# A change to a kernel

A Trainium2 kernel in Tile for eight cores. Each change is traced through the code before it is run; then its result is given, and at the end why.

## The reference

~~~python
import numpy as np
import jax
import jax.numpy as jnp
def _softmax(x, axis=-1):
    return jax.nn.softmax(x, axis=axis)
def _gelu(x):
    return jax.nn.gelu(x, approximate=True)
def _silu(x):
    return jax.nn.silu(x)
def _sigmoid(x):
    return jax.nn.sigmoid(x)
def _layernorm(x, axis=-1, eps=1e-05):
    m = jnp.mean(x, axis=axis, keepdims=True)
    v = jnp.var(x, axis=axis, keepdims=True)
    return (x - m) / jnp.sqrt(v + eps)
def _scatter_add(tgt, idx, src, axis=0):
    return tgt.at[idx].add(src)
def _segment_sum(src, seg, n):
    return jax.ops.segment_sum(src, seg, n)
kernel_name = 'mk_flamingo_gated_d1_seqx_r8_10fcb5'
def setup_float32(seed: int=0):
    np.random.seed(seed)
    _w = jnp.asarray
    def _rec_inputs():
        import jax
        import jax.numpy as jnp
        _rk = jax.random.key(0)
        x = -0.0002928 + 1 * jax.random.normal(jax.random.fold_in(_rk, 1), (16, 128, 128), jnp.float32)
        _lenS = 128 - jax.random.randint(jax.random.fold_in(_rk, 7), (16,), 0, max(1, 128 // 4) + 1, jnp.int32)
        _lenS2 = 128 - jax.random.randint(jax.random.fold_in(_rk, 8), (16,), 0, max(1, 128 // 4) + 1, jnp.int32)
        _ctx_1024P = jax.random.normal(jax.random.fold_in(_rk, 11), (16, 16, 128), jnp.float32)
        _ctx_1024c = jax.random.dirichlet(jax.random.fold_in(_rk, 511), 0.3 * jnp.ones((16,), jnp.float32), (16, 128))
        _ctx_1024t = jnp.einsum('bsk,bkd->bsd', _ctx_1024c, _ctx_1024P)
        _ctx_1024t = _ctx_1024t * jax.lax.rsqrt(jnp.mean(jnp.square(_ctx_1024t)) + 1e-12) * 0.953939
        ctx_1024 = -1.39393e-06 + 0.999914 * (_ctx_1024t + 0.3 * jax.random.normal(jax.random.fold_in(_rk, 611), (16, 128, 128), jnp.float32))
        _g = jax.random.normal(jax.random.fold_in(_rk, 9001), (2, 1), jnp.float32)
        _g = jnp.sign(_g) * jnp.maximum(jnp.abs(_g), 1.0) + (_g == 0) * 1.0
        g_xattn = _g[0]
        g_ffn = _g[1]
        return (x, ctx_1024, g_xattn, g_ffn)
    x, ctx_1024, g_xattn, g_ffn = _rec_inputs()
    def _L0_xattn_setup():
        import jax, jax.numpy as jnp
        import numpy as np
        B, T, D, H = (2, 256, 128, 16)
        DH = D // H
        key = jax.random.key(0)
        ks = jax.random.split(key, 11)
        s = 1.0 / np.sqrt(D)
        return {'q': jax.random.normal(ks[0], (B, T, D), jnp.float32), 'k': jax.random.normal(ks[1], (B, T, D), jnp.float32), 'v': jax.random.normal(ks[2], (B, T, D), jnp.float32), 'wq_w': jax.random.normal(ks[3], (D, D), jnp.float32) * s, 'wq_b': jnp.zeros((D,), jnp.float32), 'wk_w': jax.random.normal(ks[4], (D, D), jnp.float32) * s, 'wk_b': jnp.zeros((D,), jnp.float32), 'wv_w': jax.random.normal(ks[5], (D, D), jnp.float32) * s, 'wv_b': jnp.zeros((D,), jnp.float32), 'wo_w': jax.random.normal(ks[6], (D, D), jnp.float32) * s, 'wo_b': jnp.zeros((D,), jnp.float32)}
    _L0_xattn_all = _L0_xattn_setup()
    _L0_xattn_in = {k: v for k, v in _L0_xattn_all.items() if k in ('wq_w', 'wq_b', 'wk_w', 'wk_b', 'wv_w', 'wv_b', 'wo_w', 'wo_b')}
    del _L0_xattn_all
    def _L0_ffn_setup():
        import jax, jax.numpy as jnp
        import numpy as np
        B, S, D, H, E = (4, 256, 128, 512, 8)
        key = jax.random.key(0)
        ks = jax.random.split(key, 8)
        s_d = 1.0 / np.sqrt(D)
        s_h = 1.0 / np.sqrt(H)
        return {'x': jax.random.normal(ks[0], (B, S, D), dtype=jnp.float32), 'gate_w': jax.random.uniform(ks[1], (E, D), jnp.float32, -s_d, s_d), 'gate_b': jax.random.uniform(ks[2], (E,), jnp.float32, -s_d, s_d), 'w1': jax.random.uniform(ks[3], (E, H, D), jnp.float32, -s_d, s_d), 'b1': jax.random.uniform(ks[4], (E, H), jnp.float32, -s_d, s_d), 'w2': jax.random.uniform(ks[5], (E, D, H), jnp.float32, -s_h, s_h), 'b2': jax.random.uniform(ks[6], (E, D), jnp.float32, -s_h, s_h)}
    _L0_ffn_all = _L0_ffn_setup()
    _L0_ffn_in = {k: v for k, v in _L0_ffn_all.items() if k in ('gate_w', 'gate_b', 'w1', 'b1', 'w2', 'b2')}
    del _L0_ffn_all
    return {'x': x, 'ctx_1024': ctx_1024, 'g_xattn': g_xattn, 'g_ffn': g_ffn, 'L0_xattn_wq_w': _L0_xattn_in['wq_w'], 'L0_xattn_wq_b': _L0_xattn_in['wq_b'], 'L0_xattn_wk_w': _L0_xattn_in['wk_w'], 'L0_xattn_wk_b': _L0_xattn_in['wk_b'], 'L0_xattn_wv_w': _L0_xattn_in['wv_w'], 'L0_xattn_wv_b': _L0_xattn_in['wv_b'], 'L0_xattn_wo_w': _L0_xattn_in['wo_w'], 'L0_xattn_wo_b': _L0_xattn_in['wo_b'], 'L0_ffn_gate_w': _L0_ffn_in['gate_w'], 'L0_ffn_gate_b': _L0_ffn_in['gate_b'], 'L0_ffn_w1': _L0_ffn_in['w1'], 'L0_ffn_b1': _L0_ffn_in['b1'], 'L0_ffn_w2': _L0_ffn_in['w2'], 'L0_ffn_b2': _L0_ffn_in['b2']}
def reference_float32(x, ctx_1024, g_xattn, g_ffn, L0_xattn_wq_w, L0_xattn_wq_b, L0_xattn_wk_w, L0_xattn_wk_b, L0_xattn_wv_w, L0_xattn_wv_b, L0_xattn_wo_w, L0_xattn_wo_b, L0_ffn_gate_w, L0_ffn_gate_b, L0_ffn_w1, L0_ffn_b1, L0_ffn_w2, L0_ffn_b2):
    import jax
    import jax.numpy as jnp
    def _L0_xattn_ref(q, k, v, wq_w, wq_b, wk_w, wk_b, wv_w, wv_b, wo_w, wo_b):
        import jax, jax.numpy as jnp
        import numpy as np
        B, T, D, H = (2, 256, 128, 16)
        DH = D // H
        b, t, d = q.shape
        wq = (q @ wq_w.T + wq_b).reshape(b, t, H, DH)
        wk = (k @ wk_w.T + wk_b).reshape(b, t, H, DH)
        wv = (v @ wv_w.T + wv_b).reshape(b, t, H, DH)
        scores = jnp.einsum('bthd,bshd->bhts', wq, wk) / jnp.sqrt(jnp.float32(DH))
        probs = jax.nn.softmax(scores, axis=-1)
        attn = jnp.einsum('bhts,bshd->bthd', probs, wv)
        attn = attn.reshape(b, t, d)
        return attn @ wo_w.T + wo_b
    def _L0_ffn_ref(x, gate_w, gate_b, w1, b1, w2, b2):
        import jax, jax.numpy as jnp
        import numpy as np
        B, S, D, H, E = (4, 256, 128, 512, 8)
        b, s, d = x.shape
        xf = x.reshape(-1, d)
        logits = xf @ gate_w.T + gate_b
        top1 = jnp.argmax(logits, axis=-1)
        out = jnp.zeros_like(xf)
        n_experts = w1.shape[0]
        for e in range(n_experts):
            h = jax.nn.relu(xf @ w1[e].T + b1[e])
            y = h @ w2[e].T + b2[e]
            out = out + jnp.where((top1 == e)[:, None], y, jnp.zeros((), y.dtype))
        return out.reshape(b, s, d)
    x = x + jnp.tanh(g_xattn[0]) * _L0_xattn_ref(_layernorm(x, axis=-1), ctx_1024, ctx_1024, L0_xattn_wq_w, L0_xattn_wq_b, L0_xattn_wk_w, L0_xattn_wk_b, L0_xattn_wv_w, L0_xattn_wv_b, L0_xattn_wo_w, L0_xattn_wo_b)
    x = x + jnp.tanh(g_ffn[0]) * _L0_ffn_ref(_layernorm(x, axis=-1), L0_ffn_gate_w, L0_ffn_gate_b, L0_ffn_w1, L0_ffn_b1, L0_ffn_w2, L0_ffn_b2)
    return x
_drawn_inputs = setup_float32
def setup_float32(seed=0):
    import zlib
    import numpy as np
    out = dict(_drawn_inputs(seed))
    spreads = {'L0_xattn_wq_b': (0.0, 0.1),
     'L0_xattn_wk_b': (0.0, 0.8),
     'L0_xattn_wv_b': (0.0, 0.1),
     'L0_xattn_wo_b': (0.0, 0.1)}
    factors = {'L0_ffn_b1': 3.234}
    for name, (base, spread) in spreads.items():
        noise = np.random.default_rng([zlib.crc32(name.encode()), seed]).standard_normal(out[name].shape)
        drawn = base * np.exp(spread * noise) if base else spread * noise
        out[name] = jnp.asarray(drawn.astype(out[name].dtype))
    for name, factor in factors.items():
        out[name] = (out[name] * factor).astype(out[name].dtype)
    return out
def setup_inputs():
    return {k: jnp.asarray(v).astype(jnp.bfloat16) for k, v in setup_float32(0).items()}
def reference(**inputs):
    out = reference_float32(**{k: v.astype(jnp.float32) for k, v in inputs.items()})
    return jax.tree.map(lambda v: v.astype(jnp.bfloat16), out)
~~~

## The kernel

This version passes the check below. Lines that stand in the diff are not repeated here, as marked.

~~~python
import numpy as np
import concourse.bass as bass
import concourse.tile as tile
from concourse import mybir
from concourse.masks import make_identity
BF = mybir.dt.bfloat16
F32 = mybir.dt.float32
U32 = mybir.dt.uint32
ACT = mybir.ActivationFunctionType
OP = mybir.AluOpType
AX = mybir.AxisListType
GROUPS = [list(range(8))]
CORES = ("core_a", "core_b", "hbm")
EPS = 1e-5
def input_shard_spec():
    return {
        "x": (CORES, None, None),
        "ctx_1024": (CORES, None, None),
        "L0_ffn_w1": (CORES, None, None),
        "L0_ffn_w2": (CORES, None, None),
    }
def kernel(tc, ins, outs):
    nc = tc.nc
    ins = {k: v[:] for k, v in ins.items()}
    x, ctx = ins["x"], ins["ctx_1024"]
    out = outs[0][:]
    with (
        tc.sbuf_pool(name="const", bufs=1) as cp,
        tc.sbuf_pool(name="work", bufs=1) as wp,
# ... lines 30 to 40 stand in the diff
        wo_sb = wp.tile([128, 128], BF, name="wo_sb")
        w1_sb = wp.tile([128, 4, 128], BF, name="w1_sb")
        w2_sb = wp.tile([128, 512], BF, name="w2_sb")
        bq_r = cp.tile([1, 128], BF, name="bq_r")
        bk_r = cp.tile([1, 128], BF, name="bk_r")
        bv_r = cp.tile([1, 128], BF, name="bv_r")
        bo_r = cp.tile([1, 128], BF, name="bo_r")
# ... lines 48 to 102 stand in the diff
            nc.vector.tensor_scalar(out=e[:], in0=e[:], scalar1=1.0, scalar2=None, op0=OP.add)
            r = cp.tile([128, 1], F32, name="tr" + nm)
# ... lines 105 to 194 stand in the diff
        gsum = cp.tile([8, 1], F32, name="gsum")
        nc.vector.tensor_reduce(out=gsum[:], in_=gate_sb[:], axis=AX.X, op=OP.add)
        gmean = cp.tile([8, 1], F32, name="gmean")
        nc.vector.tensor_scalar(out=gmean[:], in0=gsum[:], scalar1=1.0 / 128, scalar2=None, op0=OP.mult)
        gc = cp.tile([8, 128], F32, name="gc")
        nc.vector.tensor_scalar(out=gc[:], in0=gate_sb[:], scalar1=gmean[:], scalar2=None, op0=OP.subtract)
# ... lines 201 to 321 stand in the diff
~~~

## The check

Each version is built for the chip and then run in the instruction-level simulator with its race detector on. The run must end, and the outputs must be finite and agree with the reference within bounds. A version can fail by a data race, a semaphore race, a deadlock, NaN or inf, wrong values, a read of memory that it has not written, or a refusal by the build. The simulator fills memory that was never written with NaN and refuses most reads of bytes that still belong to an earlier tile. Tile gives a tile its slot at its first write; tiles of one tag take their slots in the order in which the code first writes them, while other ready work may be reordered; a deadlock over slots is found when the kernel is built.

## Change 1, to the kernel above

~~~diff
--- before.py
+++ after.py
@@ -30,11 +30,11 @@
         tc.psum_pool(name="ps", bufs=1) as pp,
     ):
         nbank = [0]
-        def bank(shape, dt=F32, tag="ps", bufs=8, name=None):
+        def bank(shape, dt=F32, tag="m", bufs=2, name=None):
             nbank[0] += 1
             return pp.tile(shape, dt, tag=tag, bufs=bufs, name=name or f"b{nbank[0]}")
+        x_sb = wp.tile([128, 2, 128], BF, name="x_sb")
         ctx_sb = wp.tile([128, 2, 128], BF, name="ctx_sb")
-        x_sb = wp.tile([128, 2, 128], BF, name="x_sb")
         wk_sb = wp.tile([128, 128], BF, name="wk_sb")
         wq_sb = wp.tile([128, 128], BF, name="wq_sb")
         wv_sb = wp.tile([128, 128], BF, name="wv_sb")
@@ -48,55 +48,53 @@
         bo_c = cp.tile([128, 1], BF, name="bo_c")
         gate_sb = cp.tile([8, 128], BF, name="gate_sb")
         gb_r = cp.tile([128, 8], BF, name="gb_r")
-        b1_sb = cp.tile([8, 512], BF, name="b1_sb")
-        b2_sb = cp.tile([8, 128], BF, name="b2_sb")
+        b1_sb = cp.tile([128, 512], BF, name="b1_sb")
+        b2_sb = cp.tile([128, 128], BF, name="b2_sb")
         gx_b = cp.tile([128, 1], BF, name="gx_b")
         gf_b = cp.tile([128, 1], BF, name="gf_b")
         nc.sync.dma_start(out=x_sb[:], in_=x.rearrange("b t d -> t b d"))
         nc.scalar.dma_start(out=ctx_sb[:], in_=ctx.rearrange("b t d -> t b d"))
         nc.sync.dma_start(out=wq_sb[:], in_=ins["L0_xattn_wq_w"])
         nc.scalar.dma_start(out=wk_sb[:], in_=ins["L0_xattn_wk_w"])
-        nc.sync.dma_start(out=w1_sb[:], in_=ins["L0_ffn_w1"].rearrange("e (c h) d -> h (e c) d", c=4))
-        nc.gpsimd.dma_start(out=w2_sb[:], in_=ins["L0_ffn_w2"].rearrange("e d h -> d (e h)"))
         nc.scalar.dma_start(out=wv_sb[:], in_=ins["L0_xattn_wv_w"])
+        nc.scalar.preload_act_table_set("natural_log_exp_and_others")
+        ident = cp.tile([128, 128], BF, name="ident")
+        make_identity(nc, ident[:])
         nc.sync.dma_start(out=bq_r[:], in_=ins["L0_xattn_wq_b"].unsqueeze(0))
         nc.sync.dma_start(out=bk_r[:], in_=ins["L0_xattn_wk_b"].unsqueeze(0))
+        nc.sync.dma_start(out=w1_sb[:], in_=ins["L0_ffn_w1"].rearrange("e (c h) d -> h (e c) d", c=4))
+        nc.gpsimd.dma_start(out=gx_b[:], in_=ins["g_xattn"].unsqueeze(0).broadcast_to([128, 1]))
+        nc.gpsimd.dma_start(out=gate_sb[:], in_=ins["L0_ffn_gate_w"])
+        nc.sync.dma_start(out=w2_sb[:], in_=ins["L0_ffn_w2"].rearrange("e d h -> d (e h)"))
+        nc.sync.dma_start(out=wo_sb[:], in_=ins["L0_xattn_wo_w"])
         nc.sync.dma_start(out=bv_r[:], in_=ins["L0_xattn_wv_b"].unsqueeze(0))
-        nc.sync.dma_start(out=wo_sb[:], in_=ins["L0_xattn_wo_w"])
-        nc.gpsimd.dma_start(out=gate_sb[:], in_=ins["L0_ffn_gate_w"])
-        nc.gpsimd.dma_start(out=gx_b[:], in_=ins["g_xattn"].unsqueeze(0).broadcast_to([128, 1]))
+        nc.sync.dma_start(out=bo_r[:], in_=ins["L0_xattn_wo_b"].unsqueeze(0))
+        nc.gpsimd.dma_start(out=bo_c[:], in_=ins["L0_xattn_wo_b"].unsqueeze(1))
+        nc.gpsimd.dma_start(out=gb_r[:], in_=ins["L0_ffn_gate_b"].unsqueeze(0).broadcast_to([128, 8]))
         nc.gpsimd.dma_start(out=gf_b[:], in_=ins["g_ffn"].unsqueeze(0).broadcast_to([128, 1]))
-        nc.sync.dma_start(out=bo_r[:], in_=ins["L0_xattn_wo_b"].unsqueeze(0))
-        nc.sync.dma_start(out=bo_c[:], in_=ins["L0_xattn_wo_b"].unsqueeze(1))
-        nc.gpsimd.dma_start(out=gb_r[:], in_=ins["L0_ffn_gate_b"].unsqueeze(0).broadcast_to([128, 8]))
-        nc.sync.dma_start(out=b1_sb[:], in_=ins["L0_ffn_b1"])
-        nc.sync.dma_start(out=b2_sb[:], in_=ins["L0_ffn_b2"])
-        ident = cp.tile([128, 128], BF, name="ident")
-        make_identity(nc, ident[:])
+        nc.gpsimd.memset(b1_sb[:], 0.0)
+        nc.gpsimd.memset(b2_sb[:], 0.0)
+        nc.sync.dma_start(out=b1_sb[0:8, :], in_=ins["L0_ffn_b1"])
+        nc.sync.dma_start(out=b2_sb[0:8, :], in_=ins["L0_ffn_b2"])
         ones_r = cp.tile([1, 256], BF, name="ones_r")
         nc.vector.memset(ones_r[:], 1.0)
-        ones_s = cp.tile([128, 32], BF, name="ones_s")
-        nc.vector.memset(ones_s[:], 1.0)
-        mpad = cp.tile([128, 2, 4, 32], BF, name="mpad")
-        nc.vector.memset(mpad[:], 0.0)
+        eps_t = cp.tile([128, 1], F32, name="eps_t")
+        nc.vector.memset(eps_t[:], EPS)
+        mk = [cp.tile([128, 128], BF, name=f"mk{b}") for b in range(2)]
+        for b in range(2):
+            nc.vector.memset(mk[b][:], 0.0)
+        v = wp.tile([128, 2, 16, 9], BF, name="v")
+        nc.vector.memset(v[:, :, :, 8:9], 1.0)
         mask4 = cp.tile([128, 4], F32, name="mask4")
         nc.vector.tensor_reduce(
             out=mask4[:], in_=ident[:].rearrange("p (g j d) -> p j g d", g=4, j=4),
             axis=AX.XY, op=OP.add)
-        sel4 = cp.tile([128, 4], F32, name="sel4")
-        nc.vector.tensor_reduce(
-            out=sel4[:], in_=ident[:].rearrange("p (g r) -> p r g", g=4)[:, 0:4, :],
-            axis=AX.X, op=OP.add)
-        sel = cp.tile([128, 4, 128], BF, name="sel")
-        nc.gpsimd.tensor_copy(out=sel[:], in_=sel4[:].unsqueeze(2).broadcast_to([128, 4, 128]))
         eid = cp.tile([128, 8, 128], BF, name="eid")
         for e in range(8):
-            nc.gpsimd.tensor_scalar(out=eid[:, e, :], in0=ident[:], scalar1=float(e + 1), scalar2=None, op0=OP.mult)
+            nc.gpsimd.tensor_scalar(out=eid[:, e, :], in0=ident[:], scalar1=float(e + 1), scalar2=-1.0, op0=OP.mult, op1=OP.add)
         iota8 = cp.tile([128, 8], F32, name="iota8")
-        nc.gpsimd.iota(iota8[:], pattern=[[1, 8]], base=1, channel_multiplier=0,
+        nc.gpsimd.iota(iota8[:], pattern=[[1, 8]], base=0, channel_multiplier=0,
                        allow_small_or_imprecise_dtypes=True)
-        eps_t = cp.tile([128, 1], F32, name="eps_t")
-        nc.vector.memset(eps_t[:], EPS)
         def tanh_of(g, nm):
             e = cp.tile([128, 1], F32, name="te" + nm)
             nc.scalar.activation(out=e[:], in_=g, func=ACT.Exp, scale=2.0)
@@ -105,90 +103,106 @@
             nc.vector.reciprocal(out=r[:], in_=e[:])
             nc.vector.tensor_scalar(out=r[:], in0=r[:], scalar1=-2.0, scalar2=1.0, op0=OP.mult, op1=OP.add)
             return r
-        tgx = tanh_of(gx_b[:], "x")
-        tgf = tanh_of(gf_b[:], "f")
+        def transposed(src, dst, eng):
+            t = bank([128, 128], BF, tag="m")
+            nc.tensor.transpose(t[:], src, ident[:])
+            if eng is nc.scalar:
+                nc.scalar.copy(out=dst, in_=t[:])
+            else:
+                eng.tensor_copy(out=dst, in_=t[:])
+        def ln_stats(src, nm):
+            st = wp.tile([128, 6], F32, name="st" + nm)
+            mv = wp.tile([128, 2], F32, name="mv" + nm)
+            rs = wp.tile([128, 1], F32, name="rs" + nm)
+            ln = wp.tile([128, 1], F32, name="ln" + nm)
+            nc.vector.bn_stats(out=st[:], in_=src)
+            nc.vector.bn_aggr(out=mv[:], in_=st[:])
+            nc.scalar.activation(out=ln[:], in_=mv[:, 1:2], func=ACT.Ln, bias=eps_t[:])
+            nc.scalar.activation(out=rs[:], in_=ln[:], func=ACT.Exp, scale=-0.5)
+            return mv, rs
+        def ln_apply(src, dst, mv, rs):
+            nc.vector.tensor_scalar(out=dst, in0=src, scalar1=mv[:, 0:1], scalar2=rs[:], op0=OP.subtract, op1=OP.mult)
+        ctxT = wp.tile([128, 256], BF, name="ctxT")
+        xT = wp.tile([128, 256], BF, name="xT")
+        xn = wp.tile([128, 2, 128], BF, name="xn")
+        xnT = [wp.tile([128, 128], BF, name=f"xnT{b}") for b in range(2)]
+        wkT = wp.tile([128, 128], BF, name="wkT")
+        wqT = wp.tile([128, 128], BF, name="wqT")
+        wvT = wp.tile([128, 128], BF, name="wvT")
+        kT = wp.tile([128, 2, 128], BF, name="kT")
+        qm = [wp.tile([128, 4, 128], BF, name=f"qm{b}") for b in range(2)]
+        stats = [ln_stats(x_sb[:, b, :], f"1{b}") for b in range(2)]
+        t = bank([128, 2, 128], BF, tag="m")
+        for b in range(2):
+            nc.tensor.transpose(t[:, b, :], ctx_sb[:, b, :], ident[:])
+        nc.scalar.copy(out=ctxT[:], in_=t[:].rearrange("p b t -> p (b t)"))
+        transposed(wq_sb[:], wqT[:], nc.vector)
+        transposed(wk_sb[:], wkT[:], nc.scalar)
+        for b in range(2):
+            ln_apply(x_sb[:, b, :], xn[:, b, :], *stats[b])
+        for b in range(2):
+            transposed(xn[:, b, :], xnT[b][:], nc.vector)
+        kps = bank([128, 256], tag="m")
+        nc.tensor.matmul(kps[:], lhsT=bk_r[:], rhs=ones_r[:], start=True, stop=False)
+        nc.tensor.matmul(kps[:], lhsT=wkT[:], rhs=ctxT[:], start=False, stop=True)
+        nc.scalar.copy(out=kT[:].rearrange("p b t -> p (b t)"), in_=kps[:])
+        for b in range(2):
+            qps = bank([128, 128], tag="m")
+            nc.tensor.matmul(qps[:], lhsT=bq_r[:], rhs=ones_r[:, 0:128], start=True, stop=False)
+            nc.tensor.matmul(qps[:], lhsT=wqT[:], rhs=xnT[b][:], start=False, stop=True)
+            for j in range(4):
+                if j < 2:
+                    nc.vector.tensor_scalar(out=qm[b][:, j, :], in0=qps[:], scalar1=mask4[:, j:j + 1], scalar2=None, op0=OP.mult)
+                else:
+                    nc.scalar.activation(out=qm[b][:, j, :], in_=qps[:], func=ACT.Copy, scale=mask4[:, j:j + 1])
+        scale = 1.0 / float(np.sqrt(8.0))
+        pT = [[wp.tile([128, 512], BF, name=f"pT{b}{g}") for g in range(4)] for b in range(2)]
+        def scores(b):
+            for g in range(4):
+                r = slice(32 * g, 32 * g + 32)
+                s = bank([128, 4, 128], tag="s", bufs=2)
+                for j in range(4):
+                    nc.tensor.matmul(s[:, j, :], lhsT=qm[b][r, j, :], rhs=kT[r, b, :], start=True, stop=True)
+                nm = wp.tile([128, 4], BF, name=f"nm{b}{g}")
+                nc.vector.tensor_reduce(out=nm[:], in_=s[:], axis=AX.X, op=OP.max, negate=True)
+                st = bank([128, 512], tag="st", bufs=2)
+                nc.tensor.matmul(st[:], lhsT=kT[r, b, :], rhs=qm[b][r].rearrange("p j t -> p (j t)"), start=True, stop=False)
+                for j in range(4):
+                    nc.tensor.matmul(st[:, j * 128:(j + 1) * 128], lhsT=nm[:, j:j + 1].broadcast_to([128, 128]), rhs=ident[:], start=False, stop=(j == 3))
+                nc.scalar.activation(out=pT[b][g][:], in_=st[:], func=ACT.Exp, scale=scale)
+        scores(0)
+        transposed(wv_sb[:], wvT[:], nc.scalar)
+        vps = bank([128, 2, 128], tag="m")
+        for b in range(2):
+            nc.tensor.matmul(vps[:, b, :], lhsT=ones_r[:, 0:128], rhs=bv_r[:], start=True, stop=False)
+            nc.tensor.matmul(vps[:, b, :], lhsT=ctxT[:, b * 128:(b + 1) * 128], rhs=wvT[:], start=False, stop=True)
+        nc.scalar.copy(out=v[:, :, :, 0:8], in_=vps[:].rearrange("p b (h d) -> p b h d", d=8))
         w1all = wp.tile([128, 8, 512], BF, name="w1all")
         w2all = wp.tile([128, 8, 512], BF, name="w2all")
         w1T = wp.tile([128, 512], BF, name="w1T")
         w2T = wp.tile([128, 512], BF, name="w2T")
-        t1 = bank([128, 4, 128], BF)
+        t1 = bank([128, 4, 128], BF, tag="m")
         for c in range(4):
             nc.tensor.transpose(t1[:, c, :], w1_sb[:, c, :], ident[:])
         nc.scalar.copy(out=w1T[:], in_=t1[:].rearrange("p c h -> p (c h)"))
-        t2 = bank([128, 4, 128], BF)
+        t2 = bank([128, 4, 128], BF, tag="m")
         for c in range(4):
             nc.tensor.transpose(t2[:, c, :], w2_sb[:, c * 128:(c + 1) * 128], ident[:])
-        nc.vector.tensor_copy(out=w2T[:], in_=t2[:].rearrange("p c h -> p (c h)"))
+        nc.scalar.copy(out=w2T[:], in_=t2[:].rearrange("p c h -> p (c h)"))
         with tc.collective(replica_groups=GROUPS, shared_outs=[w1all[:], w2all[:]], sems=2) as cc:
             cc.remote_dma_broadcast_einops(w1all[:], w1T[:], remote_sem=cc.sems[0], repeat="R p f -> S p R f")
             cc.remote_dma_broadcast_einops(w2all[:], w2T[:], remote_sem=cc.sems[1], repeat="R p f -> S p R f")
             cc.wait_inc(cc.sems[0], 16, acquire=[w1all[:]])
             cc.wait_inc(cc.sems[1], 16, acquire=[w2all[:]])
-        def transposed(src, dst, eng):
-            t = bank([128, 128], BF)
-            nc.tensor.transpose(t[:], src, ident[:])
-            if eng is nc.scalar:
-                nc.scalar.copy(out=dst, in_=t[:])
-            else:
-                eng.tensor_copy(out=dst, in_=t[:])
-        ctxT = wp.tile([128, 256], BF, name="ctxT")
-        xT = wp.tile([128, 256], BF, name="xT")
-        wkT = wp.tile([128, 128], BF, name="wkT")
-        wqT = wp.tile([128, 128], BF, name="wqT")
-        wvT = wp.tile([128, 128], BF, name="wvT")
-        t = bank([128, 2, 128], BF)
-        for b in range(2):
-            nc.tensor.transpose(t[:, b, :], ctx_sb[:, b, :], ident[:])
-        nc.scalar.copy(out=ctxT[:], in_=t[:].rearrange("p b t -> p (b t)"))
-        transposed(wk_sb[:], wkT[:], nc.scalar)
-        transposed(wq_sb[:], wqT[:], nc.vector)
-        transposed(wv_sb[:], wvT[:], nc.scalar)
-        xn = wp.tile([128, 2, 128], BF, name="xn")
-        def layernorm(src, dst, nm):
-            st = wp.tile([128, 6], F32, name="st" + nm)
-            mv = wp.tile([128, 2], F32, name="mv" + nm)
-            rs = wp.tile([128, 1], F32, name="rs" + nm)
-            nc.vector.bn_stats(out=st[:], in_=src)
-            nc.vector.bn_aggr(out=mv[:], in_=st[:])
-            ln = wp.tile([128, 1], F32, name="ln" + nm)
-            nc.scalar.activation(out=ln[:], in_=mv[:, 1:2], func=ACT.Ln, bias=eps_t[:])
-            nc.scalar.activation(out=rs[:], in_=ln[:], func=ACT.Exp, scale=-0.5)
-            nc.vector.tensor_scalar(out=dst, in0=src, scalar1=mv[:, 0:1], scalar2=rs[:], op0=OP.subtract, op1=OP.mult)
-            return rs
-        for b in range(2):
-            layernorm(x_sb[:, b, :], xn[:, b, :], f"1{b}")
-        xnT = wp.tile([128, 256], BF, name="xnT")
-        t = bank([128, 2, 128], BF)
-        for b in range(2):
-            nc.tensor.transpose(t[:, b, :], xn[:, b, :], ident[:])
-        nc.vector.tensor_copy(out=xnT[:], in_=t[:].rearrange("p b t -> p (b t)"))
-        kT = wp.tile([128, 2, 128], BF, name="kT")
-        kps = bank([128, 256])
-        nc.tensor.matmul(kps[:], lhsT=wkT[:], rhs=ctxT[:], start=True, stop=False)
-        nc.tensor.matmul(kps[:], lhsT=bk_r[:], rhs=ones_r[:], start=False, stop=True)
-        nc.scalar.copy(out=kT[:].rearrange("p b t -> p (b t)"), in_=kps[:])
-        qm = wp.tile([128, 2, 4, 128], BF, name="qm")
-        qps = bank([128, 2, 128])
-        nc.tensor.matmul(qps[:].rearrange("p b t -> p (b t)"), lhsT=wqT[:], rhs=xnT[:], start=True, stop=False)
-        nc.tensor.matmul(qps[:].rearrange("p b t -> p (b t)"), lhsT=bq_r[:], rhs=ones_r[:], start=False, stop=True)
-        for b in range(2):
-            for j in range(4):
-                if j < 2:
-                    nc.vector.tensor_scalar(out=qm[:, b, j, :], in0=qps[:, b, :], scalar1=mask4[:, j:j + 1], scalar2=None, op0=OP.mult)
-                else:
-                    nc.scalar.activation(out=qm[:, b, j, :], in_=qps[:, b, :], func=ACT.Copy, scale=mask4[:, j:j + 1])
-        v = wp.tile([128, 2, 128], BF, name="v")
-        vps = bank([128, 2, 128])
-        for b in range(2):
-            nc.tensor.matmul(vps[:, b, :], lhsT=ctxT[:, b * 128:(b + 1) * 128], rhs=wvT[:], start=True, stop=False)
-            nc.tensor.matmul(vps[:, b, :], lhsT=ones_r[:, 0:128], rhs=bv_r[:], start=False, stop=True)
-        nc.scalar.copy(out=v[:].rearrange("p b t -> p (b t)"), in_=vps[:].rearrange("p b t -> p (b t)"))
-        woT = wp.tile([128, 128], BF, name="woT")
-        transposed(wo_sb[:], woT[:], nc.vector)
-        woTj = wp.tile([128, 4, 128], BF, name="woTj")
-        for j in range(4):
-            nc.gpsimd.tensor_scalar(out=woTj[:, j, :], in0=woT[:], scalar1=mask4[:, j:j + 1], scalar2=None, op0=OP.mult)
-        t = bank([128, 2, 128], BF)
+        tgx = tanh_of(gx_b[:], "x")
+        tgf = tanh_of(gf_b[:], "f")
+        wog = wp.tile([128, 136], BF, name="wog")
+        idg = wp.tile([128, 136], BF, name="idg")
+        nc.gpsimd.tensor_copy(out=idg[:, 0:128], in_=ident[:])
+        t = bank([128, 128], BF, tag="m")
+        nc.tensor.transpose(t[:], wo_sb[:], ident[:])
+        nc.scalar.activation(out=wog[:, 0:128], in_=t[:], func=ACT.Copy, scale=tgx[:])
+        t = bank([128, 2, 128], BF, tag="m")
         for b in range(2):
             nc.tensor.transpose(t[:, b, :], x_sb[:, b, :], ident[:])
         nc.scalar.copy(out=xT[:], in_=t[:].rearrange("p b t -> p (b t)"))
@@ -201,121 +215,98 @@
         ghl = cp.tile([8, 2, 128], BF, name="ghl")
         nc.vector.tensor_copy(out=ghl[:, 0, :], in_=gc[:])
         nc.vector.tensor_tensor(out=ghl[:, 1, :], in0=gc[:], in1=ghl[:, 0, :], op=OP.subtract)
-        t = bank([128, 2, 8], BF)
+        t = bank([128, 2, 8], BF, tag="m")
         for i in range(2):
             nc.tensor.transpose(t[:, i, :], ghl[:, i, :], ident[0:8, 0:8])
         gT = cp.tile([128, 2, 8], BF, name="gT")
         nc.vector.tensor_copy(out=gT[:], in_=t[:])
-        wogp = bank([128, 8])
-        nc.tensor.matmul(wogp[:], lhsT=wo_sb[:], rhs=gT[:, 0, :], start=True, stop=False)
-        nc.tensor.matmul(wogp[:], lhsT=wo_sb[:], rhs=gT[:, 1, :], start=False, stop=True)
-        wogj = cp.tile([128, 4, 8], BF, name="wogj")
-        for j in range(4):
-            nc.vector.tensor_scalar(out=wogj[:, j, :], in0=wogp[:], scalar1=mask4[:, j:j + 1], scalar2=tgx[:], op0=OP.mult, op1=OP.mult)
-        bogp = bank([1, 8])
-        nc.tensor.matmul(bogp[:], lhsT=bo_c[:], rhs=gT[:, 0, :], start=True, stop=False)
-        nc.tensor.matmul(bogp[:], lhsT=bo_c[:], rhs=gT[:, 1, :], start=False, stop=True)
-        bog = cp.tile([1, 8], BF, name="bog")
-        nc.vector.tensor_scalar(out=bog[:], in0=bogp[:], scalar1=tgx[0:1, :], scalar2=None, op0=OP.mult)
-        scale = 1.0 / float(np.sqrt(8.0))
-        pT = wp.tile([128, 2, 4, 512], BF, name="pT")
-        negm = [None, None]
-        for b in range(2):
-            for g in range(4):
-                s = bank([128, 4, 128])
-                r = slice(32 * g, 32 * g + 32)
-                for j in range(4):
-                    nc.tensor.matmul(s[:, j, :], lhsT=qm[r, b, j, :], rhs=kT[r, b, :], start=True, stop=True)
-                nc.vector.tensor_reduce(out=mpad[:, b, g, 0:4], in_=s[:], axis=AX.X, op=OP.max, negate=True)
-            mt = bank([128, 128], BF)
-            nc.tensor.transpose(mt[:], mpad[:, b].rearrange("p g r -> p (g r)"), ident[:])
-            nm = wp.tile([128, 128], BF, name=f"negm{b}")
-            nc.vector.tensor_copy(out=nm[:], in_=mt[:])
-            negm[b] = nm
-            for g in range(4):
-                r = slice(32 * g, 32 * g + 32)
-                st = bank([128, 512])
-                nc.tensor.matmul(st[:], lhsT=kT[r, b, :], rhs=qm[r, b].rearrange("p j t -> p (j t)"), start=True, stop=False)
-                for j in range(4):
-                    nc.tensor.matmul(st[:, j * 128:(j + 1) * 128], lhsT=sel[r, j, :], rhs=nm[r, :], start=False, stop=(j == 3))
-                nc.scalar.activation(out=pT[:, b, g, :], in_=st[:], func=ACT.Exp, scale=scale)
+        nc.vector.tensor_copy(out=idg[:, 128:136], in_=gT[:, 0, :])
+        wogp = bank([128, 8], tag="m")
+        for i in range(2):
+            nc.tensor.matmul(wogp[:], lhsT=wo_sb[:], rhs=gT[:, i, :], start=(i == 0), stop=(i == 1))
+        nc.vector.tensor_scalar(out=wog[:, 128:136], in0=wogp[:], scalar1=tgx[:], scalar2=None, op0=OP.mult)
+        bog = cp.tile([1, 136], BF, name="bog")
+        nc.vector.tensor_scalar(out=bog[:, 0:128], in0=bo_r[:], scalar1=tgx[0:1, :], scalar2=None, op0=OP.mult)
+        bogp = bank([1, 8], tag="m")
+        for i in range(2):
+            nc.tensor.matmul(bogp[:], lhsT=bo_c[:], rhs=gT[:, i, :], start=(i == 0), stop=(i == 1))
+        nc.vector.tensor_scalar(out=bog[:, 128:136], in0=bogp[:], scalar1=tgx[0:1, :], scalar2=None, op0=OP.mult)
+        scores(1)
         x1 = wp.tile([128, 2, 128], F32, name="x1")
-        xn2 = wp.tile([128, 2, 128], BF, name="xn2")
-        an = wp.tile([128, 2, 512], BF, name="an")
-        diagm = wp.tile([128, 2, 8, 128], BF, name="diagm")
-        xm = wp.tile([128, 2, 8, 128], BF, name="xm")
-        mT = wp.tile([8, 2, 128], BF, name="mT")
-        hT = wp.tile([128, 2, 4, 128], BF, name="hT")
-        ysb = wp.tile([128, 2, 8, 128], BF, name="ysb")
-        outsb = wp.tile([128, 2, 128], BF, name="outsb")
-        for b in range(2):
-            av = bank([128, 512])
-            sm = bank([128, 512])
-            for g in range(4):
-                r = slice(32 * g, 32 * g + 32)
-                nc.tensor.matmul(av[r, :], lhsT=v[:, b, r], rhs=pT[:, b, g, :], start=True, stop=True)
-                nc.tensor.matmul(sm[r, :], lhsT=ones_s[:], rhs=pT[:, b, g, :], start=True, stop=True)
-            rc = wp.tile([128, 512], F32, name=f"rc{b}")
-            nc.vector.reciprocal(out=rc[:], in_=sm[:])
-            nc.vector.tensor_tensor(out=an[:, b, :], in0=av[:], in1=rc[:], op=OP.mult)
-            yo = bank([128, 128])
-            u = bank([128, 8])
-            for j in range(4):
-                a = an[:, b, j * 128:(j + 1) * 128]
-                nc.tensor.matmul(yo[:], lhsT=a, rhs=woTj[:, j, :], start=(j == 0), stop=False)
-                nc.tensor.matmul(u[:], lhsT=a, rhs=wogj[:, j, :], start=(j == 0), stop=False)
-            nc.tensor.matmul(yo[:], lhsT=ones_r[:, 0:128], rhs=bo_r[:], start=False, stop=True)
-            for i in range(2):
-                nc.tensor.matmul(u[:], lhsT=xT[:, b * 128:(b + 1) * 128], rhs=gT[:, i, :], start=False, stop=False)
-            nc.tensor.matmul(u[:], lhsT=ones_r[:, 0:128], rhs=bog[:], start=False, stop=True)
-            nc.vector.scalar_tensor_tensor(out=x1[:, b, :], in0=yo[:], scalar=tgx[:], in1=x_sb[:, b, :], op0=OP.mult, op1=OP.add)
-            rs = layernorm(x1[:, b, :], xn2[:, b, :], f"2{b}")
+        xn2 = [wp.tile([128, 128], BF, name=f"xn2{b}") for b in range(2)]
+        an = [wp.tile([128, 16, 8], BF, name=f"an{b}") for b in range(2)]
+        anT = [wp.tile([128, 128], BF, name=f"anT{b}") for b in range(2)]
+        diagm = [wp.tile([128, 8, 128], BF, name=f"diagm{b}") for b in range(2)]
+        xm = [[wp.tile([128, 4, 128], BF, name=f"xm{b}{h}") for h in range(2)] for b in range(2)]
+        mT = [wp.tile([128, 128], BF, name=f"mT{b}") for b in range(2)]
+        hT = [[wp.tile([128, 2, 128], BF, name=f"hT{b}{h}") for h in range(2)] for b in range(2)]
+        ysb = [[wp.tile([128, 4, 128], BF, name=f"ysb{b}{h}") for h in range(2)] for b in range(2)]
+        outsb = [wp.tile([128, 128], BF, name=f"outsb{b}") for b in range(2)]
+        def attend(b):
+            xp1 = bank([128, 136], tag="x1", bufs=2)
+            xTb = xT[:, b * 128:(b + 1) * 128]
+            nc.tensor.matmul(xp1[:], lhsT=xTb, rhs=idg[:], start=True, stop=False)
+            nc.tensor.matmul(xp1[:, 128:136], lhsT=xTb, rhs=gT[:, 1, :], start=False, stop=False)
+            nc.tensor.matmul(xp1[:], lhsT=ones_r[:, 0:128], rhs=bog[:], start=False, stop=False)
+            av = bank([128, 16, 9], tag="m")
+            for h in range(16):
+                nc.tensor.matmul(av[:, h, :], lhsT=pT[b][h // 4][:, (h % 4) * 128:(h % 4 + 1) * 128], rhs=v[:, b, h, :], start=True, stop=True)
+            rc = wp.tile([128, 16, 1], F32, name=f"rc{b}")
+            nc.vector.reciprocal(out=rc[:], in_=av[:, :, 8:9])
+            nc.vector.tensor_tensor(out=an[b][:], in0=av[:, :, 0:8], in1=rc[:].broadcast_to([128, 16, 8]), op=OP.mult)
+            transposed(an[b][:].rearrange("p h d -> p (h d)"), anT[b][:], nc.vector)
+            nc.tensor.matmul(xp1[:], lhsT=anT[b][:], rhs=wog[:], start=False, stop=True)
+            mv, rs = ln_stats(xp1[:, 0:128], f"2{b}")
+            nc.scalar.copy(out=x1[:, b, :], in_=xp1[:, 0:128])
             lg = wp.tile([128, 8], F32, name=f"lg{b}")
-            nc.vector.scalar_tensor_tensor(out=lg[:], in0=u[:], scalar=rs[:], in1=gb_r[:], op0=OP.mult, op1=OP.add)
+            nc.vector.scalar_tensor_tensor(out=lg[:], in0=xp1[:, 128:136], scalar=rs[:], in1=gb_r[:], op0=OP.mult, op1=OP.add)
             m8 = wp.tile([128, 8], F32, name=f"m8{b}")
             i8 = wp.tile([128, 8], U32, name=f"i8{b}")
-            i1 = wp.tile([128, 1], F32, name=f"i1{b}")
-            mk = wp.tile([128, 8], BF, name=f"mk{b}")
             nc.vector.max(out=m8[:], in_=lg[:])
+            ln_apply(xp1[:, 0:128], xn2[b][:], mv, rs)
             nc.vector.max_index(out=i8[:], in_max=m8[:], in_values=lg[:])
-            nc.vector.tensor_scalar(out=i1[:], in0=i8[:, 0:1], scalar1=1.0, scalar2=None, op0=OP.add)
-            nc.vector.tensor_scalar(out=diagm[:, b], in0=eid[:], scalar1=i1[:], scalar2=None, op0=OP.is_equal)
-            nc.vector.tensor_scalar(out=mk[:], in0=iota8[:], scalar1=i1[:], scalar2=None, op0=OP.is_equal)
-            tp = bank([8, 128], BF)
-            nc.tensor.transpose(tp[:], mk[:], ident[:])
-            nc.scalar.copy(out=mT[:, b, :], in_=tp[:])
             for hf in range(2):
-                xp = bank([128, 4, 128])
-                nc.tensor.matmul(xp[:], lhsT=xn2[:, b, :], rhs=diagm[:, b, 4 * hf:4 * hf + 4, :], start=True, stop=True)
-                if hf == 0:
-                    nc.vector.tensor_copy(out=xm[:, b, 0:4, :], in_=xp[:])
-                else:
-                    nc.scalar.copy(out=xm[:, b, 4:8, :], in_=xp[:])
-        for b in range(2):
-            hp = bank([128, 4, 128])
+                nc.vector.tensor_scalar(out=diagm[b][:, 4 * hf:4 * hf + 4, :], in0=eid[:, 4 * hf:4 * hf + 4, :], scalar1=i8[:, 0:1], scalar2=None, op0=OP.is_equal)
+            nc.vector.tensor_scalar(out=mk[b][:, 0:8], in0=iota8[:], scalar1=i8[:, 0:1], scalar2=None, op0=OP.is_equal)
+            for hf in range(2):
+                xp = bank([128, 4, 128], tag="m")
+                nc.tensor.matmul(xp[:], lhsT=xn2[b][:], rhs=diagm[b][:, 4 * hf:4 * hf + 4, :], start=True, stop=True)
+                nc.vector.tensor_copy(out=xm[b][hf][:, 0:2, :], in_=xp[:, 0:2, :])
+                nc.scalar.copy(out=xm[b][hf][:, 2:4, :], in_=xp[:, 2:4, :])
+            transposed(mk[b][:], mT[b][:], nc.scalar)
+        def ffn(b):
+            hp = [bank([128, 2, 128], tag="st", bufs=2) for _ in range(2)]
+            for e in range(4):
+                for c in range(4):
+                    nc.tensor.matmul(hp[c // 2][:, c % 2, :], lhsT=w1all[:, e, c * 128:(c + 1) * 128], rhs=xm[b][0][:, e, :], start=(e == 0 and c % 2 == 0), stop=False, skip_group_check=True)
             for c in range(4):
-                for e in range(8):
-                    nc.tensor.matmul(hp[:, c, :], lhsT=w1all[:, e, c * 128:(c + 1) * 128], rhs=xm[:, b, e, :], start=(e == 0), stop=False)
-                nc.tensor.matmul(hp[:, c, :], lhsT=b1_sb[:, c * 128:(c + 1) * 128], rhs=mT[:, b, :], start=False, stop=True)
-            nc.scalar.activation(out=hT[:, b], in_=hp[:], func=ACT.Relu)
+                nc.tensor.matmul(hp[c // 2][:, c % 2, :], lhsT=b1_sb[:, c * 128:(c + 1) * 128], rhs=mT[b][:], start=False, stop=False, skip_group_check=True)
+                for e in range(4, 8):
+                    nc.tensor.matmul(hp[c // 2][:, c % 2, :], lhsT=w1all[:, e, c * 128:(c + 1) * 128], rhs=xm[b][1][:, e - 4, :], start=False, stop=(e == 7), skip_group_check=True)
+                if c == 1:
+                    nc.vector.tensor_scalar(out=hT[b][0][:], in0=hp[0][:], scalar1=0.0, scalar2=None, op0=OP.max)
+                if c == 3:
+                    nc.scalar.activation(out=hT[b][1][:], in_=hp[1][:], func=ACT.Relu)
+            fp = bank([128, 128], tag="m")
             for hf in range(2):
-                yp = bank([128, 4, 128])
+                yp = bank([128, 4, 128], tag="s", bufs=2)
                 for c in range(4):
-                    nc.tensor.matmul(yp[:], lhsT=hT[:, b, c, :],
+                    nc.tensor.matmul(yp[:], lhsT=hT[b][c // 2][:, c % 2, :],
                                      rhs=w2all[:, 4 * hf:4 * hf + 4, c * 128:(c + 1) * 128],
                                      start=(c == 0), stop=(c == 3))
-                if hf == 0:
-                    nc.vector.tensor_copy(out=ysb[:, b, 0:4, :], in_=yp[:])
-                else:
-                    nc.scalar.copy(out=ysb[:, b, 4:8, :], in_=yp[:])
-            fp = bank([128, 128])
+                nc.vector.tensor_copy(out=ysb[b][hf][:, 0:2, :], in_=yp[:, 0:2, :])
+                nc.scalar.copy(out=ysb[b][hf][:, 2:4, :], in_=yp[:, 2:4, :])
+            nc.tensor.matmul(fp[:], lhsT=mT[b][:], rhs=b2_sb[:], start=True, stop=False)
             for e in range(8):
-                nc.tensor.matmul(fp[:], lhsT=diagm[:, b, e, :], rhs=ysb[:, b, e, :], start=(e == 0), stop=False)
-            nc.tensor.matmul(fp[:], lhsT=mT[:, b, :], rhs=b2_sb[:], start=False, stop=True)
-            nc.vector.scalar_tensor_tensor(out=outsb[:, b, :], in0=fp[:], scalar=tgf[:], in1=x1[:, b, :], op0=OP.mult, op1=OP.add)
-        every = wp.tile([128, 8, 256], BF, name="every")
-        with tc.collective(replica_groups=GROUPS, shared_outs=[every[:]], sems=1) as cc:
-            (recv,) = cc.sems
-            cc.remote_dma_broadcast_einops(every[:], outsb[:].rearrange("p b d -> p (b d)"), remote_sem=recv, repeat="R p f -> S p R f")
-            cc.wait_inc(recv, 16, acquire=[every[:]])
-        nc.sync.dma_start(out=out.rearrange("(r b) t d -> t (r b) d", r=8), in_=every[:].rearrange("p r (b d) -> p (r b) d", b=2))
+                nc.tensor.matmul(fp[:], lhsT=diagm[b][:, e, :], rhs=ysb[b][e // 4][:, e % 4, :], start=False, stop=(e == 7))
+            nc.vector.scalar_tensor_tensor(out=outsb[b][:], in0=fp[:], scalar=tgf[:], in1=x1[:, b, :], op0=OP.mult, op1=OP.add)
+        attend(0)
+        attend(1)
+        every = [wp.tile([64, 8, 256], BF, name=f"every{b}") for b in range(2)]
+        with tc.collective(replica_groups=GROUPS, shared_outs=[every[0][:], every[1][:]], sems=2) as cc:
+            for b in range(2):
+                ffn(b)
+                cc.remote_dma_broadcast_einops(every[b][:], outsb[b][:], remote_sem=cc.sems[b], repeat="R (p w) f -> S p R (w f)", sizes={"w": 2})
+                cc.wait_inc(cc.sems[b], 16, acquire=[every[b][:]])
+                nc.sync.dma_start(
+                    out=out.rearrange("(r b) (p w) d -> b p r (w d)", b=2, w=2)[b], in_=every[b][:])
~~~

### Trace

1. The diff, in order.
- `bank` defaults to tag "m", bufs=2. Tags "s", "st" and "x1" appear, each bufs=2.
- `b1_sb`, `b2_sb` grow to 128 rows, memset to zero, with DMA into rows 0:8. Loads are reordered and a table preload is added.
- `mk`, `v` with a ones column, `eid` with diagonal e and -1 elsewhere, `iota8` from base 0. `ones_s`, `mpad`, `sel` are removed.
- `ln_stats`/`ln_apply` replace `layernorm`; the projections start from the bias.
- `scores(b)` adds `nm` by an identity matmul instead of a transpose and `sel`.
- The first collective moves behind `scores(0)`.
- `wog`, `idg`, `bog` are 136 wide; `attend` accumulates x1 and the logits in `xp1`.
- `ffn` uses two `hp` banks. The final collective encloses both `ffn` calls and the stores; `every` is two [64, 8, 256] tiles.

2. PSUM: 2 + 2 + 2 + 2 = 8 tiles, each padded to a bank. The largest, [128, 512] F32, is 2048 bytes, and `av` is 16*9*4 = 576 bytes. All eight banks are used, none over.

3. Can slots form a cycle? In `attend(0)`, `xp1` takes an "x1" slot and stays open while "m" serves `av`, the `an` transpose, two `xp` and the mask transpose; each has a reader that needs no later "m" tile. `attend(1)` takes the second "x1" slot. In `ffn`, both `hp` take "st", first written at e=0, c=0 and c=2. `fp` is created before `yp`, but is first written after the `yp` matmuls and sits on another tag. `hp[0]` frees at its max, `hp[1]` at its Relu. No tile waits on a later one of its tag.

4. Does `hp` accumulate correctly? `start=(e == 0 and c % 2 == 0)`: c=0 clears bank 0's bits and writes columns 0:128. c=1 has start false, finds its bits clear and overwrites. At c=2 the other bank does the same. Trips e=1..3 add; then the bias and e=4..7 add. The Trainium skill's PSUM page describes this idiom: first_mm once per bank, disjoint columns. `hp[0]` is read after c=1, when bank 0 is finished. The result is complete.

5. `scores`, b=0, g=0: `s[:, j, :]` is [t, s'] from 32-row operands; four single matmuls on disjoint columns each start and stop, so clearing bits harms nothing. `nm[t, j]` is the negated maximum over s'. `st` is [s', (j t)]; the matmul with lhsT `nm[:, j:j+1]` broadcast over 128 columns and rhs `ident` gives sum over t of nm[t,j]*ident[t,t'] = nm[t',j] in every row. g=3 uses rows 96:128 the same way. A K=32 matmul followed by a K=128 matmul into one bank raises the row-tile question: the collision measured is for different row tiles of one tiling mode, whereas these differ in array size, and matmuls complete in program order. The step-0 weight operand keeps its 128 partitions in dim 0, and its later step stays in the row.

6. Head layout: `pT[b][h // 4]`, columns (h%4)*128, is head 4g+j, channels 32g+8j = 8h. `v[:, b, h, 0:8]` holds those channels and column 8 is memset to 1, untouched by the copy into 0:8. So `av[:, h, 8]` is the sum of exponentials. `an` divides by it with in0 in PSUM and in1 in SBUF, so only one PSUM tensor. h=0 and h=15 (g=3, j=3) both index inside the tiles.

7. `xp1`: `xTb` times `idg` gives x and x·g_hi; then x·g_lo into 128:136; bias row; then `anT` times `wog`. `wog[:, 0:128]` is wo transposed times tgx; `wog[:, 128:136]` is wo_sb.T·g times tgx. Only the first matmul starts, and the last covers all 136 columns. Every column of `wog`, `idg` and `bog` is written: 0:128 and 128:136 separately. Gate rows are centred, so the mean cancels and `lg` = logits*rs + gb. Extra bf16 rounding of tgx*wo affects only x1's attention term; the gate weights were already rounded after scaling.

8. Routing: `eid` diagonal is e, `i8` is 0..7, so `is_equal` gives a one on the diagonal for the chosen expert; off-diagonal -1 never equals an index. Base 0 in `iota8` matches. Is a uint32 pointer scalar legal? The Trainium skill's page on DVE scalar operands lists unsigned 32-bit ones as converted to fp32 on load. `mk[b]` columns 8:128 are zero from the memset, so `mT` rows 8:128 are zero, and the padded bias rows are zero too: finite products, no NaN from unwritten rows.

9. Two engines read halves of `xp` and `yp` in one bank. Same-bank accesses by two engines within a tile are ordered by the framework, so no collision. Gpsimd touches only SBUF (`idg`, `eid`, memsets).

10. Sources moved earlier or later: `ident` is made before all transposes; `mask4` precedes `qm`; `eps_t` precedes `ln_stats`; `tgx` precedes `wog`; `ctxT` and `wvT` precede `vps`. `w1all`/`w2all` are acquired before `ffn`.

11. Final collective: each b has its own semaphore, awaited at 16 with `every[b]` acquired before its store. Could the wait for b=0 block peers? Every core computes `ffn(0)` and sends before waiting, and `ffn(0)` depends on no b=1 arrival. No cycle is shown.

12. The layout: "R (p w) f -> S p R (w f)" with w=2 sends rows 2p, 2p+1 to partition p, slot R. The output view "b p r (w d)" places them at batch 2r+b, rows 2p, 2p+1; p=63 gives 126, 127. The source split, however, steps partitions in a non-leading dim if emitted as one pattern, and the Trainium skill's DMA page warns that such a pattern mis-addresses. How the helper lowers it is not printed; it takes `sizes` for just such a split, so no fault is shown.

13. No certain fault was met. The riskiest new access is the partition-split source of the last broadcast, whose indices close against the `out` view; next is compute and store inside the collective, closed by `wait_inc(... acquire=[every[b][:]])`. A pass is the forecast.

Verdict before the run: it passes the check (chance of passing: 75 in 100).

### Result

The version passed the check.

## Why change 1 passed

A near version gave wrong values:

~~~text
AssertionError: relative error 4.676215e-02 > 2e-2
assert 0.04676214662948957 < 0.02
~~~

From that version to this one:

~~~diff
--- before.py
+++ after.py
@@ -279,5 +279,5 @@
             for e in range(4):
                 for c in range(4):
-                    nc.tensor.matmul(hp[c // 2][:, c % 2, :], lhsT=w1all[:, e, c * 128:(c + 1) * 128], rhs=xm[b][0][:, e, :], start=(e == 0), stop=False, skip_group_check=True)
+                    nc.tensor.matmul(hp[c // 2][:, c % 2, :], lhsT=w1all[:, e, c * 128:(c + 1) * 128], rhs=xm[b][0][:, e, :], start=(e == 0 and c % 2 == 0), stop=False, skip_group_check=True)
             for c in range(4):
                 nc.tensor.matmul(hp[c // 2][:, c % 2, :], lhsT=b1_sb[:, c * 128:(c + 1) * 128], rhs=mT[b][:], start=False, stop=False, skip_group_check=True)
~~~

The easiest place to break was the hidden accumulation in `ffn`, where two column blocks of one `hp` tile are open at once. The loop runs e outside c, so each bank is written c=0, c=1 (or c=2, c=3) for e=0, then again for e=1 to 3.

The rule is the Trainium skill's, on its PSUM page: a matmul that starts a group clears the written-bits of the whole 2 KiB bank on the quadrants it writes, not only of its own columns. With `start=(e == 0 and c % 2 == 0)` only the first matmul in each bank clears. The c=1 and c=3 matmuls find their bits clear and overwrite, and all later ones add.

The near version had `start=(e == 0)`. There c=1 at e=0 cleared the bits of block c=0 after it had been written, so its e=1 matmul overwrote the e=0 product; block c=2 lost its product to c=3 likewise. Tokens routed to expert 0 therefore lost that contribution in half of the hidden blocks, while for other tokens `xm` of expert 0 is zero. That fits a finite, partial error: "relative error 4.676215e-02 > 2e-2". The bank clearing is the skill's measurement on trn2; the chip itself was not run here.

The trace in hindsight. The forecast was right, and step 4 decided it: it traced the bits of both `hp` banks. Step 3 keeps `xp1` open too long: the code places its last reader, `ln_apply`, before the two `xp` and the mask transpose; the slip only makes the slot check stricter. Step 11 argues "Could the wait for b=0 block peers?" as though the wait held an engine; `wait_inc` by default executes nothing, and this core's later accesses to `every[b]` wait. Its conclusion stands.

Step 9 rested on the framework ordering same-bank accesses. Step 12 rested on the unprinted lowering of the helper; the pass settles that doubt for the simulator, not for the chip. Step 5's row-tile question stays open for the chip.

To carry over. When a change interleaves accumulation groups in one PSUM bank and quadrant, follow the written-bits matmul by matmul and check that only the first one issued there starts, since a later start makes the other group's next matmul overwrite.
